# A change to a kernel

A Trainium2 kernel in raw Bass. Each change is traced through the code before it is run; then its result is given, and at the end why.

## The inputs

From the reference program:

~~~python
kernel_name = 'mk_adaln_d1_jaxref_r8_66064e'
_drawn_inputs = setup_inputs
def setup_inputs(seed: int=0):
    np.random.seed(seed)
    _w = jnp.asarray
    def _L0_attn_setup():
        import jax, jax.numpy as jnp
        import numpy as np
        H = 16
        def _split_heads(t):
            B, N, D = t.shape
            return t.reshape(B, N, H, D // H).transpose(0, 2, 1, 3)
        key = jax.random.key(seed)
        ks = jax.random.split(key, 9)
        B, N, D = (4, 512, 128)
        mk = lambda k, shape: jax.random.normal(k, shape, dtype=jnp.float32) * 0.02
        return {'x': jax.random.normal(ks[0], (B, N, D), dtype=jnp.float32), 'Wq': mk(ks[1], (D, D)), 'bq': mk(ks[2], (D,)), 'Wk': mk(ks[3], (D, D)), 'bk': mk(ks[4], (D,)), 'Wv': mk(ks[5], (D, D)), 'bv': mk(ks[6], (D,)), 'Wo': mk(ks[7], (D, D)), 'bo': mk(ks[8], (D,))}
    _L0_attn_in = _L0_attn_setup()
    def _L0_ffn_setup():
        import jax, jax.numpy as jnp
        import numpy as np
        D = 128
        E = 8
        K = 2
        DF = 512
        B, S = (2, 256)
        EPS_LN = 1e-05
        EPS_TOPK = 1e-08
        def _xavier(key, shape, fan_in, fan_out, dtype=jnp.float32):
            bound = float(np.sqrt(6.0 / (fan_in + fan_out)))
            return jax.random.uniform(key, shape, dtype, -bound, bound)
        key = jax.random.key(seed)
        kx, kg, k1, k2 = jax.random.split(key, 4)
        return {'x': jax.random.normal(kx, (B, S, D), jnp.float32), 'gamma': jnp.ones((D,), jnp.float32), 'beta': jnp.zeros((D,), jnp.float32), 'Wg': _xavier(kg, (E, D), D, E), 'bg': jnp.zeros((E,), jnp.float32), 'W1': _xavier(k1, (E, DF, D), D, DF), 'b1': jnp.zeros((E, DF), jnp.float32), 'W2': _xavier(k2, (E, D, DF), DF, D), 'b2': jnp.zeros((E, D), jnp.float32)}
    _L0_ffn_in = _L0_ffn_setup()
    _L0_c = _w((lambda *s: np.random.randn(*s).astype(np.float32) * 0.05)(8, 128))
    _L0_wmod = _w((lambda *s: np.random.randn(*s).astype(np.float32) * 0.05)(128, 6 * 128) * 128 ** (-0.5))
    _d = {'L0_attn_x': _L0_attn_in['x'], 'L0_attn_Wq': _L0_attn_in['Wq'], 'L0_attn_bq': _L0_attn_in['bq'], 'L0_attn_Wk': _L0_attn_in['Wk'], 'L0_attn_bk': _L0_attn_in['bk'], 'L0_attn_Wv': _L0_attn_in['Wv'], 'L0_attn_bv': _L0_attn_in['bv'], 'L0_attn_Wo': _L0_attn_in['Wo'], 'L0_attn_bo': _L0_attn_in['bo'], 'L0_ffn_gamma': _L0_ffn_in['gamma'], 'L0_ffn_beta': _L0_ffn_in['beta'], 'L0_ffn_Wg': _L0_ffn_in['Wg'], 'L0_ffn_bg': _L0_ffn_in['bg'], 'L0_ffn_W1': _L0_ffn_in['W1'], 'L0_ffn_b1': _L0_ffn_in['b1'], 'L0_ffn_W2': _L0_ffn_in['W2'], 'L0_ffn_b2': _L0_ffn_in['b2'], 'L0_c': _L0_c, 'L0_wmod': _L0_wmod}
    _x0 = _d['L0_attn_x']
    _d['L0_attn_x'] = jax.random.normal(jax.random.fold_in(jax.random.key(seed), 1), (8, 512, 128), dtype=_x0.dtype)
    del _x0
    return _d
def setup_inputs(seed=0):
    import zlib
    import numpy as np
    out = dict(_drawn_inputs(seed))
    spreads = {'L0_ffn_gamma': (1.0, 0.2),
     'L0_ffn_beta': (0.0, 0.307),
     'L0_ffn_bg': (0.0, 0.529),
     'L0_ffn_b1': (0.0, 0.526),
     'L0_ffn_b2': (0.0, 0.432)}
    factors = {'L0_attn_Wq': 8.0,
     'L0_attn_bq': 8.0,
     'L0_attn_Wv': 8.0,
     'L0_attn_bv': 8.0,
     'L0_attn_Wo': 8.0,
     'L0_attn_bo': 8.0}
    for name, (base, spread) in spreads.items():
        noise = np.random.default_rng([zlib.crc32(name.encode()), seed]).standard_normal(out[name].shape)
        drawn = base * np.exp(spread * noise) if base else spread * noise
        out[name] = jnp.asarray(drawn.astype(out[name].dtype))
    for name, factor in factors.items():
        out[name] = (out[name] * factor).astype(out[name].dtype)
    return out
~~~

## The kernel

This version passes the check below.

~~~python
from contextlib import ExitStack
import concourse.bass as bass
from concourse import mybir
F32 = mybir.dt.float32
F32R = mybir.dt.float32r
ACT = mybir.ActivationFunctionType
ALU = mybir.AluOpType
AX = mybir.AxisListType
P = 128
NB = 8
NJ = 4
TOK = P * NJ
G = 4
NG = NB // G
HEADS, DH = 16, 8
E = 8
CH = 4
NCH = E * CH
LAG = 3
RING = 4
LEAD = 6
STAGES = 30
STEPS = (NB - 1) * LEAD + STAGES
B_STEP = (NB - 1) * LEAD + 16
EARLY = 1
GATES_STEP = (G - 1) * LEAD + STAGES - 1
EPS_LN = 1e-5
EPS_TOPK = 1e-8
S_QK = (DH ** 0.5) ** (-0.25)
ds = bass.ds
def adaln_block(nc, x, wqv, wo, bqv, bo, gb, wg, bg, w12, b1, b2, c_t, wmod, mod_dram, w_dram, out):
    with ExitStack() as ctx:
        def sb(name, shape, dt=F32):
            return ctx.enter_context(nc.sbuf_tensor(name, shape, dt))
        names = {}
        def sem(name):
            names[name] = ctx.enter_context(nc.semaphore(name))
            return names[name]
        X = sb("X", [P, NB * TOK])
        WH = sb("WH", [P, 2 * E * 512], F32R)
        WL = sb("WL", [P, 2 * E * 512], F32R)
        XH = sb("XH", [P, NB * TOK], F32R)
        XL = sb("XL", [P, NB * TOK], F32R)
        ROWS = sb("ROWS", [P, NB, 5, P])
        HH = sb("HH", [P, RING, TOK], F32R)
        HL = sb("HL", [P, RING, TOK], F32R)
        STAGE = sb("STAGE", [P, 2, 512])
        WQV = sb("WQV", [P, 2, P])
        WO = sb("WO", [P, P])
        WG = sb("WG", [P, E])
        B1 = sb("B1", [P, NCH])
        B2 = sb("B2", [P, E])
        GB = sb("GB", [P, 2])
        BQV = sb("BQV", [64, 2, P], F32R)
        ONESR = sb("ONESR", [P, P], F32R)
        BG = sb("BG", [1, E])
        CT = sb("CT", [P, NB])
        SIL = sb("SIL", [P, 4, NB])
        MODT = sb("MODT", [P, 2, NB])
        IDENT = sb("IDENT", [P, P])
        HMASK = sb("HMASK", [P, HEADS, DH])
        NHALF = sb("NHALF", [P, NJ])
        RANK = sb("RANK", [P, E])
        ST = sb("ST", [P, 3, NB * NJ, 6])
        MV = sb("MV", [P, 3, NB * NJ, 2])
        VE = sb("VE", [P, 3, NB * NJ])
        RSTD = sb("RSTD", [P, 3, NB * NJ])
        NMR = sb("NMR", [P, 3, NB * NJ])
        SM = sb("SM", [P, 2, 3, HEADS * NJ])
        CTX = sb("CTX", [P, G, P])
        RDEN = sb("RDEN", [P, 2, G])
        MS = CTX
        GT = sb("GT", [P, 5, G * NJ, E])
        GS = sb("GS", [P, 8, G * NJ])
        WT = sb("WT", [P, P])
        ARENA = sb("ARENA", [P, 5 * G * TOK])
        def area(k):
            return ARENA[:, k * G * TOK:(k + 1) * G * TOK].rearrange("p (i n) -> p i n", i=G)
        XN, HT, V, EX, PR = (area(k) for k in range(5))
        WMOD = ARENA[:, 4 * G * TOK:4 * G * TOK + 6 * P]
        MOD8 = ARENA[0:NB, 4 * G * TOK + 6 * P:4 * G * TOK + 11 * P].rearrange("p (r n) -> p r n", r=5)
        MAG8 = ARENA[0:NB, 3 * G * TOK:3 * G * TOK + 6 * P].rearrange("p (k r n) -> p k r n", k=3, r=2)
        BRAW = ARENA[0:64, 3 * G * TOK + 6 * P:3 * G * TOK + 8 * P].rearrange("p (k n) -> p k n", k=2)
        BO = ARENA[0:NB, 3 * G * TOK + 8 * P:3 * G * TOK + 9 * P]
        ONES = ARENA[:, 3 * G * TOK + 9 * P:3 * G * TOK + 10 * P]
        HF = HT
        ACC, YW, YT, OT = (XN[:, k, :] for k in range(4))
        WB = ARENA[:, 3 * G * TOK:3 * G * TOK + E * TOK].rearrange("p (e n) -> p e n", e=E)
        bank = [ctx.enter_context(nc.psum_tensor(f"bank{k}", [P, 512], F32)) for k in range(8)]
        ld_x = [sem(f"ld_x{b}") for b in range(NB)]
        ld_mod, ld_qv, ld_small, ld_rows = sem("ld_mod"), sem("ld_qv"), sem("ld_small"), sem("ld_rows")
        ld_w = [sem("ld_w0"), sem("ld_w1")]
        s_const, s_pc, s_zero, s_es, s_sil, s_bqv, s_modp, s_modt, s_mod8p, s_mod8, s_dset, st_mod = (
            sem(n) for n in ("s_const", "s_pc", "s_zero", "s_es", "s_sil", "s_bqv", "s_modp", "s_modt", "s_mod8p",
                             "s_mod8", "s_dset", "st_mod"))
        (s_st, s_mv, s_ve, s_rstd) = ([sem(f"{n}{k}") for k in range(3)] for n in ("s_st", "s_mv", "s_ve", "s_rstd"))
        s_nmr = {k: sem(f"s_nmr{k}") for k in (0, 2)}
        (s_xn1, s_xg, s_xn1t, s_h1, s_q, s_v, s_mx, s_qs, s_vc, s_e, s_sm, s_rc, s_p, s_kx, s_pt, s_ptc, s_ctx, s_ct,
         s_m, s_ms, s_att, s_x1, s_xn2, s_t2, s_h2, s_xn3, s_xn3t, s_xf, s_xh, s_xl, s_lg, s_wt, s_wtc,
         s_r1, s_res) = (sem(n) for n in (
             "s_xn1", "s_xg", "s_xn1t", "s_h1", "s_q", "s_v", "s_mx", "s_qs", "s_vc", "s_e", "s_sm", "s_rc", "s_p",
             "s_kx", "s_pt", "s_ptc", "s_ctx", "s_ct", "s_m", "s_ms", "s_att", "s_x1", "s_xn2", "s_t2", "s_h2",
             "s_xn3", "s_xn3t", "s_xf", "s_xh", "s_xl", "s_lg", "s_wt", "s_wtc", "s_r1", "s_res"))
        s_qc, s_top, s_gz, s_gez, s_gate, s_w = sem("s_qc"), sem("s_top"), sem("s_gz"), sem("s_gez"), sem("s_gate"), sem("s_w")
        s_wh, s_wl = sem("s_wh"), sem("s_wl")
        st_w = [sem("st_w0"), sem("st_w1")]
        s_pre, s_gelu, s_hl, s_used, s_yread, s_acc, s_yt, s_ytt, s_o1, s_res2, st_out = (
            sem(n) for n in ("s_pre", "s_gelu", "s_hl", "s_used", "s_yread", "s_acc", "s_yt", "s_ytt", "s_o1",
                             "s_res2", "st_out"))
        ld_wb = [sem(f"ld_wb{e}") for e in range(E)]
        block = ctx.enter_context(nc.Block())
        x_p = x.rearrange("b (p j) d -> p b (j d)", j=NJ)
        out_p = out.rearrange("b (p j) d -> p b (j d)", j=NJ)
        heads = "p (m k) -> p m k"
        def tok(t, j):
            return t[:, j * P:(j + 1) * P]
        def per_token(t):
            return t.rearrange("p (j d) -> p j d", j=NJ)
        def at_step(t, engine_stages):
            for b in range(NB):
                stage = engine_stages.get(t - b * LEAD)
                if stage is not None:
                    stage(b)
        def first_statistics(t):
            return [t + 1] if t < NB - 1 else []
        def early_chunks(t):
            return range(EARLY * (t - B_STEP), EARLY * (t - B_STEP + 1)) if t >= B_STEP else range(0)
        LATE = EARLY * (STEPS - B_STEP)
        def weights_of_step(t):
            k = (t - 12) // 2
            return [k] if (t - 12) % 2 == 0 and 0 <= k < 2 * E else []
        def xs(b):
            return slice(b * TOK, (b + 1) * TOK)
        @block.sync
        def _(sp):
            sp.dma_start(CT[:], c_t).then_inc(ld_mod, 16)
            sp.dma_start(WMOD, wmod).then_inc(ld_mod, 16)
            for b in range(NB):
                sp.dma_start(X[:, b * TOK:(b + 1) * TOK], x_p[:, b, :]).then_inc(ld_x[b], 16)
            def weight_load(k):
                if k >= 2:
                    sp.wait_ge(s_wl, k - 1)
                sp.dma_start(STAGE[:, k % 2, :], w12[:, k * 512:(k + 1) * 512]).then_inc(ld_w[k % 2], 16)
            def gates_load(e):
                sp.dma_start(per_token(WB[:, e, :]), w_dram[0:1, :, e, :].to_broadcast([P, NJ, P])).then_inc(ld_wb[e], 16)
            weight_load(0)
            weight_load(1)
            sp.wait_ge(s_mod8, 1)
            sp.dma_start(mod_dram, MOD8[:]).then_inc(st_mod, 16)
            sp.wait_ge(st_mod, 16)
            sp.dma_start(ROWS[:], mod_dram.unsqueeze(0).to_broadcast([P, NB, 5, P])).then_inc(ld_rows, 16)
            for k in range(2, 2 * E):
                weight_load(k)
            sp.wait_ge(st_w[0], 16)
            sp.wait_ge(s_ct, NB)
            for e in range(E // 2):
                gates_load(e)
            sp.wait_ge(s_lg, NB)
            sp.wait_ge(s_xl, NB)
            for e in range(E // 2, E):
                gates_load(e)
            sp.wait_ge(st_w[1], 16)
            with sp.Fori(1, NB) as b:
                for e in range(E):
                    sp.wait_ge(s_yread, (b - 1) * E + e + 1)
                    sp.dma_start(per_token(WB[:, e, :]),
                                 w_dram[ds(b, 1), :, e, :].to_broadcast([P, NJ, P])).then_inc(ld_wb[e], 16)
                    if e == 3:
                        sp.wait_ge(s_res2, b)
                        sp.dma_start(out_p[:, ds(b - 1, 1), :], X[:, ds((b - 1) * TOK, TOK)]).then_inc(st_out, 16)
            sp.wait_ge(s_res2, NB)
            sp.dma_start(out_p[:, NB - 1, :], X[:, (NB - 1) * TOK:NB * TOK]).then_inc(st_out, 16)
            sp.wait_ge(st_out, 16 * NB)
        @block.gpsimd
        def _(pool):
            pl = nc.gpsimd
            pl.memset(IDENT[:], 0.0).then_inc(s_pc, 1)
            pl.memset(HMASK[:], S_QK * S_QK).then_inc(s_pc, 1)
            pl.memset(NHALF[:], -0.5).then_inc(s_pc, 1)
            pl.memset(ONES[:], 1.0).then_inc(s_const, 1)
            pool.wait_ge(s_pc, 3)
            pl.affine_select(out=IDENT[:], in_=IDENT[:], compare_op=ALU.not_equal, fill=1.0, base=0,
                             pattern=[[-1, P]], channel_multiplier=1).then_inc(s_const, 1)
            pl.affine_select(out=HMASK[:], in_=HMASK[:], compare_op=ALU.is_ge, fill=0.0, base=0,
                             pattern=[[-DH, HEADS], [0, DH]], channel_multiplier=1).then_inc(s_pc, 1)
            pool.wait_ge(s_pc, 4)
            pl.affine_select(out=HMASK[:], in_=HMASK[:], compare_op=ALU.is_ge, fill=0.0, base=DH - 1,
                             pattern=[[DH, HEADS], [0, DH]], channel_multiplier=-1).then_inc(s_const, 1)
            def rstd(k, b):
                at = slice(b * NJ, (b + 1) * NJ)
                pool.wait_ge(s_mv[k], b + 1)
                pl.tensor_scalar(VE[:, k, at], MV[:, k, at, 1], EPS_LN, None, ALU.add).then_inc(s_ve[k], 1)
                pool.wait_ge(s_ve[k], b + 1)
                pl.tensor_tensor(RSTD[:, k, at], VE[:, k, at], NHALF[:], ALU.pow).then_inc(s_rstd[k], 1)
            def weight_lo(k):
                pool.wait_ge(s_wh, k + 1)
                at = slice(k * 512, (k + 1) * 512)
                pl.tensor_tensor(WL[:, at], STAGE[:, k % 2, :], WH[:, at].bitcast(F32), ALU.subtract).then_inc(s_wl, 1)
            def first_norm(b):
                rstd(0, b)
            def add_bias(b):
                if b == 0:
                    pool.wait_ge(ld_rows, 16)
                xb = per_token(X[:, xs(b)])
                pool.wait_ge(s_xn1, b + 1)
                pl.tensor_tensor(xb, xb, ROWS[:, b:b + 1, 4, :].to_broadcast([P, NJ, P]), ALU.add).then_inc(s_xg, 1)
            def second_norm(b):
                rstd(1, b)
            def scale_norm(b):
                pool.wait_ge(s_xn2, b + 1)
                pl.tensor_tensor(per_token(V[:, b % G, :]), per_token(XN[:, b % G, :]),
                                 ROWS[:, b:b + 1, 2, :].to_broadcast([P, NJ, P]), ALU.mult).then_inc(s_t2, 1)
            def third_norm(b):
                rstd(2, b)
            def residual(b):
                h2 = per_token(V[:, b % G, :])
                pool.wait_ge(s_xn3, b + 1)
                pl.tensor_tensor(h2, h2, ROWS[:, b:b + 1, 3, :].to_broadcast([P, NJ, P]), ALU.mult).then_inc(s_r1, 1)
                pool.wait_ge(s_r1, b + 1)
                pl.tensor_tensor(X[:, xs(b)], X[:, xs(b)], V[:, b % G, :], ALU.add).then_inc(s_res, 1)
            stages = {10: add_bias, 17: second_norm, 19: scale_norm, 21: third_norm, 26: residual}
            first_norm(0)
            for t in range(STEPS):
                at_step(t, stages)
                for b in first_statistics(t):
                    first_norm(b)
                for k in weights_of_step(t):
                    weight_lo(k)
        @block.scalar
        def _(act):
            act.dma_start(WQV[:], wqv).then_inc(ld_qv, 16)
            act.wait_ge(s_zero, 1)
            for part in (0, 32):
                act.dma_start(BRAW[part:part + 1, :, :], bqv).then_inc(ld_qv, 16)
            act.wait_ge(ld_mod, 32)
            nc.scalar.activation(SIL[:, 0, :], CT[:], ACT.Exp, scale=-1.0).then_inc(s_es, 1)
            for dst, src in ((WO[:], wo), (WG[:], wg), (B1[:], b1), (B2[:], b2), (GB[:], gb),
                             (BO[:], bo.to_broadcast([NB, P])), (BG[:], bg)):
                act.dma_start(dst, src).then_inc(ld_small, 16)
            def norm(k, b, src, done):
                act.wait_ge(s_nmr[k], b + 1)
                for j in range(NJ):
                    a = b * NJ + j
                    last = nc.scalar.activation(tok(XN[:, b % G, :], j), tok(src, j), ACT.Identity,
                                                bias=NMR[:, k, a:a + 1], scale=RSTD[:, k, a:a + 1])
                last.then_inc(done, 1)
            def weight_hi(k):
                act.wait_ge(ld_w[k % 2], (k // 2 + 1) * 16)
                nc.scalar.activation(WH[:, k * 512:(k + 1) * 512], STAGE[:, k % 2, :], ACT.Copy).then_inc(s_wh, 1)
            def gates_store(g):
                act.wait_ge(s_wt, g + 1)
                if g > 0:
                    act.wait_ge(st_w[g - 1], 16)
                nc.scalar.activation(WT[:], bank[7][:, 0:P], ACT.Copy).then_inc(s_wtc, 1)
                act.wait_ge(s_wtc, g + 1)
                act.dma_start(w_dram[g * G:(g + 1) * G].rearrange("b j e p -> (b j e) p"), WT[:]).then_inc(st_w[g], 16)
            def first_norm(b):
                if b >= G:
                    act.wait_ge(s_xn3t, b - G + 1)
                norm(0, b, X[:, xs(b)], s_xn1)
            def modulate(b):
                if b == 0:
                    act.wait_ge(s_modt, 1)
                act.wait_ge(s_xn1t, b + 1)
                nc.scalar.activation(HT[:, b % G, :], bank[0][:], ACT.Identity, bias=MODT[:, 1, b:b + 1],
                                     scale=MODT[:, 0, b:b + 1]).then_inc(s_h1, 1)
            def exponentials(b):
                act.wait_ge(s_v, b + 1)
                if b >= G:
                    act.wait_ge(s_res, b - G + 1)
                nc.scalar.activation(V[:, b % G, :], bank[4][:], ACT.Copy).then_inc(s_vc, 1)
                act.wait_ge(s_qs, b + 1)
                nc.scalar.activation(EX[:, b % G, :], EX[:, b % G, :], ACT.Exp).then_inc(s_e, 1)
            def keys(b):
                act.wait_ge(s_p, b + 1)
                nc.scalar.activation(EX[:, b % G, :], PR[:, b % G, :], ACT.Exp, scale=S_QK).then_inc(s_kx, 1)
            def queries(b):
                act.wait_ge(s_pt, b + 1)
                nc.scalar.activation(HT[:, b % G, :], bank[3][:], ACT.Copy).then_inc(s_qc, 1)
                act.wait_ge(s_qc, b + 1)
                nc.scalar.activation(bank[3][:], bank[3][:], ACT.Exp, scale=S_QK,
                                     accum_out=RDEN[:, 0, b % G:b % G + 1]).then_inc(s_ptc, 1)
            def third_norm(b):
                norm(2, b, V[:, b % G, :], s_xn3)
            def experts_input(b):
                if b == 0:
                    act.wait_ge(ld_small, 112)
                act.wait_ge(s_xn3t, b + 1)
                nc.scalar.activation(PR[:, b % G, :], bank[7][:], ACT.Identity,
                                     bias=GB[:, 1:2], scale=GB[:, 0:1]).then_inc(s_xf, 1)
                act.wait_ge(s_xf, b + 1)
                nc.scalar.activation(XH[:, xs(b)], PR[:, b % G, :], ACT.Copy).then_inc(s_xh, 1)
            def gates_exp(g):
                act.wait_ge(s_gz, (g + 1) * G)
                nc.scalar.activation(GT[:, 1, :, :], GT[:, 0, :, :], ACT.Exp).then_inc(s_gez, 1)
            def gelus(b, chunks, first):
                for n in chunks:
                    slot = n % RING
                    done = b * NCH + n
                    act.wait_ge(s_pre, done + 1)
                    if not (first and n < RING):
                        act.wait_ge(s_used, done - RING + 1)
                    if first and n == 0:
                        act.wait_ge(s_att, NB)
                    nc.scalar.activation(HF[:, slot, :], bank[slot][:], ACT.Gelu, bias=B1[:, n:n + 1])
                    nc.scalar.activation(HH[:, slot, :], bank[slot][:], ACT.Gelu,
                                         bias=B1[:, n:n + 1]).then_inc(s_gelu, 1)
                    if first and n == LATE + 1:
                        gates_exp(NG - 1)
                    if first and n == LATE + 15:
                        gates_store(NG - 1)
            stages = {3: first_norm, 5: modulate, 8: exponentials, 10: keys, 11: queries, 24: third_norm,
                      26: experts_input}
            for t in range(STEPS):
                at_step(t, stages)
                if t == GATES_STEP:
                    gates_exp(0)
                if t == GATES_STEP + 7:
                    gates_store(0)
                for k in weights_of_step(t):
                    weight_hi(k)
                gelus(0, early_chunks(t), True)
            gelus(0, range(LATE, NCH), True)
            with act.Fori(1, NB) as b:
                gelus(b, range(NCH), False)
        @block.tensor
        def _(pe):
            mm = nc.tensor.matmul
            pe.wait_ge(ld_mod, 32)
            pe.wait_ge(s_sil, 1)
            for k, col in ((0, 1), (1, 0)):
                last = mm(bank[0][:, k * NB:(k + 1) * NB], WMOD[:, col * P:(col + 1) * P], SIL[:, 3, :],
                          start=True, stop=True)
            last.then_inc(s_modp, 1)
            mm(bank[2][0:NB, :], SIL[:, 3, :], WMOD[:, 2 * P:6 * P], start=True, stop=True).then_inc(s_mod8p, 1)
            pe.wait_ge(s_const, 3)
            pe.wait_ge(s_modt, 1)
            def transposes(dst, src):
                for j in range(NJ):
                    last = nc.tensor.transpose(tok(dst, j), tok(src, j), IDENT[:])
                return last
            def gates_transpose(g):
                pe.wait_ge(s_w, g + 1)
                pe.wait_ge(s_gz, G + 1 if g == 0 else NB)
                nc.tensor.transpose(bank[7][:, 0:P], GT[:, 4, :, :].rearrange("p a e -> p (a e)"),
                                    IDENT[:]).then_inc(s_wt, 1)
            def transpose_first_norm(b):
                pe.wait_ge(s_xn1, b + 1)
                if b > 0:
                    pe.wait_ge(s_h1, b)
                transposes(bank[0], XN[:, b % G, :]).then_inc(s_xn1t, 1)
            def project(b):
                if b == 0:
                    pe.wait_ge(s_mod8, 1)
                    pe.wait_ge(s_bqv, 2)
                    pe.wait_ge(ld_qv, 48)
                pe.wait_ge(s_h1, b + 1)
                for k, done, read in ((0, s_q, s_qs), (1, s_v, s_vc)):
                    acc = bank[2 + 2 * k]
                    if b > 0:
                        pe.wait_ge(read, b)
                    mm(acc[:], ONESR[0:64, :], BQV[:, k:k + 1, :].to_broadcast([64, NJ, P]),
                       start=True, stop=False, skip_group_check=True)
                    for j in range(NJ):
                        last = mm(tok(acc, j), tok(HT[:, b % G, :], j), WQV[:, k, :], start=False,
                                  stop=(j == NJ - 1), skip_group_check=True)
                    last.then_inc(done, 1)
            def transpose_softmax(b):
                pe.wait_ge(s_p, b + 1)
                if b > 0:
                    pe.wait_ge(s_ptc, b)
                transposes(bank[3], PR[:, b % G, :]).then_inc(s_pt, 1)
            def contexts(b):
                pe.wait_ge(s_kx, b + 1)
                pe.wait_ge(s_vc, b + 1)
                if b > 0:
                    pe.wait_ge(s_ct, b)
                for j in range(NJ):
                    last = mm(bank[1][:, 0:P], tok(V[:, b % G, :], j), tok(EX[:, b % G, :], j), start=(j == 0),
                              stop=(j == NJ - 1))
                last.then_inc(s_ctx, 1)
            def context_wo(b):
                if b == 0:
                    pe.wait_ge(ld_small, 112)
                pe.wait_ge(s_ct, b + 1)
                if b > 0:
                    pe.wait_ge(s_ms, b)
                mm(bank[5][:, 0:P], CTX[:, b % G, :], WO[:], start=True, stop=True).then_inc(s_m, 1)
            def attend(b):
                pe.wait_ge(s_ms, b + 1)
                pe.wait_ge(s_ptc, b + 1)
                if b > 0:
                    pe.wait_ge(s_x1, b)
                for j in range(NJ):
                    last = mm(tok(bank[6], j), tok(HT[:, b % G, :], j), MS[:, b % G, :], start=True, stop=True)
                last.then_inc(s_att, 1)
            def transpose_third_norm(b):
                pe.wait_ge(s_xn3, b + 1)
                if b > 0:
                    pe.wait_ge(s_gz, b)
                if b == G + 1:
                    pe.wait_ge(s_wtc, 1)
                transposes(bank[7], XN[:, b % G, :]).then_inc(s_xn3t, 1)
            def logits(b):
                pe.wait_ge(s_xf, b + 1)
                mm(bank[7][:, 0:NJ * E], ONESR[0:1, :].bitcast(F32), BG[:].unsqueeze(1).to_broadcast([1, NJ, E]),
                   start=True, stop=False, skip_group_check=True)
                for j in range(NJ):
                    last = mm(bank[7][:, j * E:(j + 1) * E], tok(PR[:, b % G, :], j), WG[:], start=False,
                              stop=(j == NJ - 1), skip_group_check=True)
                last.then_inc(s_lg, 1)
            def first_product(b, n, first):
                done = b * NCH + n
                e, c = n // CH, n % CH
                if first and n == 0:
                    pe.wait_ge(s_xl, 1)
                if first and c == 0:
                    pe.wait_ge(s_wl, 2 * (e + 1))
                if not (first and n < RING):
                    pe.wait_ge(s_gelu, done - RING + 1)
                w = slice(e * 1024 + c * P, e * 1024 + (c + 1) * P)
                at = ds(b * TOK, TOK)
                mm(bank[n % RING][:], WH[:, w], XH[:, at], start=True, stop=False)
                mm(bank[n % RING][:], WH[:, w], XL[:, at], start=False, stop=False)
                mm(bank[n % RING][:], WL[:, w], XH[:, at], start=False, stop=True).then_inc(s_pre, 1)
            def second_product(b, n, first):
                done = b * NCH + n
                e, c, slot = n // CH, n % CH, n % RING
                y = bank[4 + e % 2]
                if c == 0 and not (first and e < 2):
                    pe.wait_ge(s_yread, b * E + e - 1)
                w = slice(e * 1024 + 512 + c * P, e * 1024 + 512 + (c + 1) * P)
                pe.wait_ge(s_gelu, done + 1)
                mm(y[:], WH[:, w], HH[:, slot, :], start=(c == 0), stop=False)
                mm(y[:], WL[:, w], HH[:, slot, :], start=False, stop=False)
                pe.wait_ge(s_hl, done + 1)
                mm(y[:], WH[:, w], HL[:, slot, :], start=False, stop=(c == CH - 1)).then_inc(s_used, 1)
            def output_transposes(b):
                pe.wait_ge(s_yt, b + 1)
                transposes(bank[6], YT).then_inc(s_ytt, 1)
            def experts(b, chunks, first):
                for n in chunks:
                    first_product(b, n, first)
                    if n >= LAG:
                        second_product(b, n - LAG, first)
                    elif not first:
                        second_product(b - 1, n - LAG + NCH, False)
                    if n == 7 and not first:
                        output_transposes(b - 1)
                    if first and n == LATE + 13:
                        gates_transpose(NG - 1)
            stages = {4: transpose_first_norm, 6: project, 10: transpose_softmax, 11: contexts, 13: context_wo,
                      15: attend, 25: transpose_third_norm, 27: logits}
            for t in range(STEPS):
                at_step(t, stages)
                if t == GATES_STEP + 6:
                    gates_transpose(0)
                experts(0, early_chunks(t), True)
            experts(0, range(LATE, NCH), True)
            pe.wait_ge(s_xl, NB)
            with pe.Fori(1, NB) as b:
                experts(b, range(NCH), False)
            for n in range(NCH - LAG, NCH):
                second_product(NB - 1, n, False)
            output_transposes(NB - 1)
        @block.vector
        def _(dve):
            v = nc.vector
            v.memset(BRAW[:], 0.0).then_inc(s_zero, 1)
            for e in range(E):
                last = v.memset(RANK[:, e:e + 1], float(E - e))
            last.then_inc(s_dset, 1)
            dve.wait_ge(s_es, 1)
            dve.wait_ge(ld_mod, 32)
            v.tensor_scalar(SIL[:, 1, :], SIL[:, 0, :], 1.0, None, ALU.add).then_inc(s_dset, 1)
            dve.wait_ge(s_dset, 2)
            v.reciprocal(SIL[:, 2, :], SIL[:, 1, :]).then_inc(s_dset, 1)
            dve.wait_ge(s_dset, 3)
            v.tensor_tensor(SIL[:, 3, :], CT[:], SIL[:, 2, :], ALU.mult).then_inc(s_sil, 1)
            def stats(k, b, src):
                for j in range(NJ):
                    last = v.bn_stats(ST[:, k, b * NJ + j, :], tok(src, j))
                last.then_inc(s_st[k], 1)
                dve.wait_ge(s_st[k], b + 1)
                for j in range(NJ):
                    last = v.bn_aggr(MV[:, k, b * NJ + j, :], ST[:, k, b * NJ + j, :])
                last.then_inc(s_mv[k], 1)
            def shift(k, b):
                at = slice(b * NJ, (b + 1) * NJ)
                dve.wait_ge(s_rstd[k], b + 1)
                v.scalar_tensor_tensor(out=NMR[:, k, at], in0=MV[:, k, at, 0], scalar=-1.0, in1=RSTD[:, k, at],
                                       op0=ALU.mult, op1=ALU.mult).then_inc(s_nmr[k], 1)
            def modulation_columns():
                dve.wait_ge(s_modp, 1)
                v.tensor_scalar(MODT[:, 0, :], bank[0][:, 0:NB], 1.0, None, ALU.add)
                v.tensor_copy(MODT[:, 1, :], bank[0][:, NB:2 * NB]).then_inc(s_modt, 1)
            def bias_split():
                dve.wait_ge(ld_qv, 48)
                dve.wait_ge(s_const, 1)
                v.tensor_copy(ONESR[:], ONES[:]).then_inc(s_bqv, 1)
                v.tensor_copy(BQV[:], BRAW[:]).then_inc(s_dset, 1)
                dve.wait_ge(s_dset, 4)
                v.tensor_tensor(BQV[32:64, :, :], BRAW[32:64, :, :], BQV[32:64, :, :].bitcast(F32),
                                ALU.subtract).then_inc(s_bqv, 1)
            def modulation_rows():
                dve.wait_ge(s_mod8p, 1)
                v.tensor_copy(MOD8[:, 0:4, :], bank[2][0:NB, :].rearrange("p (r n) -> p r n", r=4)).then_inc(s_dset, 1)
                dve.wait_ge(s_dset, 5)
                g8 = MOD8[:, 0:4:3, :]
                v.scalar_tensor_tensor(out=MAG8[:, 0, :, :], in0=g8, scalar=-1.0, in1=g8, op0=ALU.mult,
                                       op1=ALU.max).then_inc(s_dset, 1)
                v.tensor_scalar(MAG8[:, 1, :, :], g8, 0.0, 2.0, ALU.is_ge, ALU.mult).then_inc(s_dset, 1)
                v.tensor_scalar(MOD8[:, 2, :], MOD8[:, 2, :], 1.0, None, ALU.add).then_inc(s_dset, 1)
                dve.wait_ge(s_dset, 8)
                v.tensor_scalar(MAG8[:, 2, :, :], MAG8[:, 0, :, :], 0.25, None, ALU.max).then_inc(s_dset, 1)
                dve.wait_ge(s_dset, 9)
                v.scalar_tensor_tensor(out=g8, in0=MAG8[:, 1, :, :], scalar=1.0, in1=MAG8[:, 2, :, :],
                                       op0=ALU.subtract, op1=ALU.mult).then_inc(s_dset, 1)
                dve.wait_ge(s_dset, 10)
                dve.wait_ge(ld_small, 112)
                v.tensor_tensor(MOD8[:, 4, :], MOD8[:, 0, :], BO[:], ALU.mult).then_inc(s_mod8, 1)
            z, ez, first_hot, eq, rest = (GT[:, k, :, :] for k in range(5))
            pr, second_hot, w = ez, eq, rest
            top, total, inv, best, rank1, second, rank2, scale = (GS[:, k, :] for k in range(8))
            linked = [0]
            def wide(t):
                return t.unsqueeze(2).to_broadcast([P, G * NJ, E])
            def link(ins):
                linked[0] += 1
                ins.then_inc(s_gate, 1)
                dve.wait_ge(s_gate, linked[0])
            def gates_shift(b):
                at = slice(b % G * NJ, (b % G + 1) * NJ)
                dve.wait_ge(s_lg, b + 1)
                part = bank[7][:, 0:NJ * E].rearrange("p (a e) -> p a e", e=E)
                v.tensor_reduce(top[:, at], part, AX.X, ALU.max).then_inc(s_top, 1)
                dve.wait_ge(s_top, b + 1)
                if b >= G:
                    dve.wait_ge(s_gez, 1)
                v.tensor_tensor(z[:, at, :], part, top[:, at].unsqueeze(2).to_broadcast([P, NJ, E]),
                                ALU.subtract).then_inc(s_gz, 1)
            def gates_softmax(g):
                dve.wait_ge(s_gez, g + 1)
                link(v.tensor_reduce(total, ez, AX.X, ALU.add))
                link(v.reciprocal(inv, total))
                link(v.tensor_tensor(pr, ez, wide(inv), ALU.mult))
            def gates_first(g):
                link(v.tensor_reduce(best, pr, AX.X, ALU.max))
                link(v.tensor_tensor(eq, pr, wide(best), ALU.is_equal))
                link(v.tensor_tensor(eq, eq, RANK[:].unsqueeze(1).to_broadcast([P, G * NJ, E]), ALU.mult))
                link(v.tensor_reduce(rank1, eq, AX.X, ALU.max))
                link(v.tensor_tensor(first_hot, eq, wide(rank1), ALU.is_equal))
            def gates_second(g):
                if g > 0:
                    dve.wait_ge(s_wt, g)
                link(v.scalar_tensor_tensor(out=rest, in0=first_hot, scalar=-2.0, in1=pr, op0=ALU.mult, op1=ALU.add))
                link(v.tensor_reduce(second, rest, AX.X, ALU.max))
                link(v.tensor_tensor(eq, rest, wide(second), ALU.is_equal))
                link(v.tensor_tensor(eq, eq, RANK[:].unsqueeze(1).to_broadcast([P, G * NJ, E]), ALU.mult))
                link(v.tensor_reduce(rank2, eq, AX.X, ALU.max))
                link(v.tensor_tensor(second_hot, eq, wide(rank2), ALU.is_equal))
            def gates_scale(g):
                link(v.tensor_tensor(first_hot, first_hot, second_hot, ALU.add))
                link(v.tensor_tensor(scale, best, second, ALU.add))
                link(v.tensor_scalar(scale, scale, EPS_TOPK, None, ALU.add))
                link(v.reciprocal(scale, scale))
                link(v.tensor_tensor(w, pr, first_hot, ALU.mult))
                v.tensor_tensor(w, w, wide(scale), ALU.mult).then_inc(s_w, 1)
            def first_stats(b):
                dve.wait_ge(ld_x[b], 16)
                stats(0, b, X[:, xs(b)])
            def first_shift(b):
                shift(0, b)
            def head_maxima(b):
                q = bank[2][:].rearrange(heads, k=DH)
                dve.wait_ge(s_q, b + 1)
                v.tensor_reduce(SM[:, b % 2, 0, :], q, AX.X, ALU.max).then_inc(s_mx, 1)
                dve.wait_ge(s_mx, b + 1)
                v.tensor_tensor(EX[:, b % G, :].rearrange(heads, k=DH), q,
                                SM[:, b % 2, 0, :].unsqueeze(2).to_broadcast([P, HEADS * NJ, DH]),
                                ALU.subtract).then_inc(s_qs, 1)
            def head_softmax(b):
                ex = EX[:, b % G, :].rearrange(heads, k=DH)
                dve.wait_ge(s_e, b + 1)
                v.tensor_reduce(SM[:, b % 2, 1, :], ex, AX.X, ALU.add).then_inc(s_sm, 1)
                dve.wait_ge(s_sm, b + 1)
                if b >= 2:
                    dve.wait_ge(s_p, b - 1)
                v.reciprocal(SM[:, b % 2, 2, :], SM[:, b % 2, 1, :]).then_inc(s_rc, 1)
                dve.wait_ge(s_rc, b + 1)
                if b == 0:
                    dve.wait_ge(s_mod8p, 1)
                    dve.wait_ge(st_mod, 16)
                if b >= G:
                    dve.wait_ge(s_lg, b - G + 1)
                    dve.wait_ge(s_xl, b - G + 1)
                v.tensor_tensor(PR[:, b % G, :].rearrange(heads, k=DH), ex,
                                SM[:, b % 2, 2, :].unsqueeze(2).to_broadcast([P, HEADS * NJ, DH]),
                                ALU.mult).then_inc(s_p, 1)
            def mask_context(b):
                dve.wait_ge(s_ctx, b + 1)
                v.tensor_tensor(CTX[:, b % G, :], bank[1][:, 0:P], HMASK[:].rearrange("p m k -> p (m k)"), ALU.mult)
                dve.wait_ge(s_ptc, b + 1)
                v.reciprocal(RDEN[:, 1, b % G:b % G + 1], RDEN[:, 0, b % G:b % G + 1]).then_inc(s_ct, 1)
            def scale_context(b):
                if b == 0:
                    dve.wait_ge(ld_rows, 16)
                dve.wait_ge(s_m, b + 1)
                v.scalar_tensor_tensor(out=MS[:, b % G, :], in0=bank[5][:, 0:P], scalar=RDEN[:, 1, b % G:b % G + 1],
                                       in1=ROWS[:, b, 0, :], op0=ALU.mult, op1=ALU.mult).then_inc(s_ms, 1)
            def add_attention(b):
                dve.wait_ge(s_att, b + 1)
                dve.wait_ge(s_xg, b + 1)
                v.tensor_tensor(X[:, xs(b)], bank[6][:], X[:, xs(b)], ALU.add).then_inc(s_x1, 1)
                dve.wait_ge(s_x1, b + 1)
                stats(1, b, X[:, xs(b)])
            def second_norm(b):
                dve.wait_ge(s_rstd[1], b + 1)
                for j in range(NJ):
                    a = b * NJ + j
                    last = v.tensor_scalar(tok(XN[:, b % G, :], j), tok(X[:, xs(b)], j), MV[:, 1, a, 0:1],
                                           RSTD[:, 1, a:a + 1], ALU.subtract, ALU.mult)
                last.then_inc(s_xn2, 1)
            def shift_norm(b):
                h2 = per_token(V[:, b % G, :])
                dve.wait_ge(s_t2, b + 1)
                v.tensor_tensor(h2, h2, ROWS[:, b:b + 1, 1, :].to_broadcast([P, NJ, P]), ALU.add).then_inc(s_h2, 1)
                dve.wait_ge(s_h2, b + 1)
                stats(2, b, V[:, b % G, :])
            def third_shift(b):
                shift(2, b)
            def input_lo(b):
                dve.wait_ge(s_xh, b + 1)
                v.tensor_tensor(XL[:, xs(b)], PR[:, b % G, :], XH[:, xs(b)].bitcast(F32), ALU.subtract).then_inc(s_xl, 1)
                gates_shift(b)
            def lo(b, n, first):
                slot = n % RING
                done = b * NCH + n
                dve.wait_ge(s_gelu, done + 1)
                if not (first and n < RING):
                    dve.wait_ge(s_used, done - RING + 1)
                v.tensor_tensor(HL[:, slot, :], HF[:, slot, :], HH[:, slot, :].bitcast(F32),
                                ALU.subtract).then_inc(s_hl, 1)
            def gated(b, e, first=False):
                done = b * E + e
                dve.wait_ge(s_used, done * CH + CH)
                dve.wait_ge(ld_wb[e], (b + 1) * 16)
                y = bank[4 + e % 2][:]
                if first and e in (0, 1, E - 1):
                    dve.wait_ge(s_xn3t, (G + e + 1) if e < 2 else NB)
                v.scalar_tensor_tensor(out=ACC if e == 0 else YW, in0=y, scalar=B2[:, e:e + 1], in1=WB[:, e, :],
                                       op0=ALU.add, op1=ALU.mult).then_inc(s_yread, 1)
                if e == 0:
                    return
                dve.wait_ge(s_yread, done + 1)
                if e > 1:
                    dve.wait_ge(s_acc, b * (E - 2) + e - 1)
                if e < E - 1:
                    v.tensor_tensor(ACC, ACC, YW, ALU.add).then_inc(s_acc, 1)
                else:
                    v.tensor_tensor(YT, ACC, YW, ALU.add).then_inc(s_yt, 1)
            def result(b):
                dve.wait_ge(s_ytt, b + 1)
                v.tensor_tensor(OT.rearrange("p (j d) -> p j d", j=NJ), bank[6][:].rearrange("p (j d) -> p j d", j=NJ),
                                ROWS[:, ds(b, 1), 3, :].to_broadcast([P, NJ, P]), ALU.mult).then_inc(s_o1, 1)
                dve.wait_ge(s_o1, b + 1)
                xr = X[:, ds(b * TOK, TOK)]
                v.tensor_tensor(xr, xr, OT, ALU.add).then_inc(s_res2, 1)
            def experts(b, chunks, first):
                for n in chunks:
                    lo(b, n, first)
                    if n % CH == 2 and n > CH:
                        gated(b, n // CH - 1, first)
                    if n == 2 and not first:
                        gated(b - 1, E - 1)
                    if n == 11 and not first:
                        result(b - 1)
                    if first and n == LATE + 4:
                        gates_softmax(NG - 1)
                    if first and n == LATE + 6:
                        gates_first(NG - 1)
                    if first and n == LATE + 8:
                        gates_second(NG - 1)
                    if first and n == LATE + 10:
                        gates_scale(NG - 1)
            stages = {2: first_shift, 7: head_maxima, 9: head_softmax, 12: mask_context,
                      14: scale_context, 16: add_attention, 18: second_norm, 20: shift_norm, 22: third_shift,
                      29: input_lo}
            gates_parts = (gates_softmax, gates_first, gates_second, gates_scale)
            first_stats(0)
            for t in range(STEPS):
                at_step(t, stages)
                for b in first_statistics(t):
                    first_stats(b)
                if t == 2:
                    modulation_columns()
                if t == 3:
                    bias_split()
                if t == 4:
                    modulation_rows()
                if 0 < t - GATES_STEP <= 4:
                    gates_parts[t - GATES_STEP - 1](0)
                experts(0, early_chunks(t), True)
            experts(0, range(LATE, NCH), True)
            dve.wait_ge(s_res, NB)
            with dve.Fori(1, NB) as b:
                experts(b, range(NCH), False)
            gated(NB - 1, E - 1)
            result(NB - 1)
def kernel(**inputs):
    import numpy as _np
    import concourse.bacc as _bacc
    from concourse.bass_utils import run_bass_kernel_spmd as _run
    a = {k: _np.asarray(v) for k, v in inputs.items()}
    d, e, f = P, E, CH * P
    w1 = a["L0_ffn_W1"].transpose(2, 0, 1)
    w2 = a["L0_ffn_W2"].transpose(0, 2, 1).reshape(e, CH, P, d).transpose(2, 0, 1, 3).reshape(P, e, CH * d)
    arrays = {
        "x": a["L0_attn_x"],
        "wqv": _np.stack([a["L0_attn_Wq"], a["L0_attn_Wv"]], axis=1), "wo": a["L0_attn_Wo"],
        "bqv": _np.stack([a["L0_attn_bq"], a["L0_attn_bv"]])[None], "bo": a["L0_attn_bo"].reshape(1, d),
        "gb": _np.stack([a["L0_ffn_gamma"], a["L0_ffn_beta"]], axis=1),
        "wg": a["L0_ffn_Wg"].T, "bg": a["L0_ffn_bg"].reshape(1, e),
        "w12": _np.stack([w1, w2], axis=2).reshape(P, 2 * e * f),
        "b1": a["L0_ffn_b1"].reshape(e * CH, P).T, "b2": a["L0_ffn_b2"].T,
        "c_t": a["L0_c"].T, "wmod": a["L0_wmod"],
    }
    arrays = {k: _np.ascontiguousarray(v) for k, v in arrays.items()}
    nc = _bacc.Bacc("TRN2", target_bir_lowering=False, num_devices=1)
    args = {k: nc.dram_tensor(k, v.shape, F32, kind="ExternalInput").ap() for k, v in arrays.items()}
    mod_dram = nc.dram_tensor("mod_dram", (NB, 5, P), F32).ap()
    w_dram = nc.dram_tensor("w_dram", (NB, NJ, E, P), F32).ap()
    out = nc.dram_tensor("out", (NB, TOK, P), F32, kind="ExternalOutput").ap()
    adaln_block(nc, mod_dram=mod_dram, w_dram=w_dram, out=out, **args)
    r = _run(nc, [arrays], core_ids=[0])
    return r.results[0]["out"]
~~~

## The check

Each version is built for the chip and then run in the instruction-level simulator with its race detector on. The run must end, and the outputs must be finite and agree with the reference within bounds. A version can fail by a data race, a semaphore race, a deadlock, NaN or inf, wrong values, a read of memory that it has not written, or a refusal by the build. The simulator fills memory that was never written with NaN and refuses most reads of bytes that still belong to an earlier tile.

## Change 1, to the kernel above

~~~diff
--- before.py
+++ after.py
@@ -19,7 +19,7 @@
 LAG = 3
 RING = 4
 LEAD = 6
-STAGES = 30
+STAGES = 27
 STEPS = (NB - 1) * LEAD + STAGES
 B_STEP = (NB - 1) * LEAD + 16
 EARLY = 1
@@ -96,10 +96,10 @@
         (s_st, s_mv, s_ve, s_rstd) = ([sem(f"{n}{k}") for k in range(3)] for n in ("s_st", "s_mv", "s_ve", "s_rstd"))
         s_nmr = {k: sem(f"s_nmr{k}") for k in (0, 2)}
         (s_xn1, s_xg, s_xn1t, s_h1, s_q, s_v, s_mx, s_qs, s_vc, s_e, s_sm, s_rc, s_p, s_kx, s_pt, s_ptc, s_ctx, s_ct,
-         s_m, s_ms, s_att, s_x1, s_xn2, s_t2, s_h2, s_xn3, s_xn3t, s_xf, s_xh, s_xl, s_lg, s_wt, s_wtc,
+         s_m, s_ms, s_att, s_x1, s_cen, s_h2, s_xn3, s_xn3t, s_xf, s_xh, s_xl, s_lg, s_wt, s_wtc,
          s_r1, s_res) = (sem(n) for n in (
              "s_xn1", "s_xg", "s_xn1t", "s_h1", "s_q", "s_v", "s_mx", "s_qs", "s_vc", "s_e", "s_sm", "s_rc", "s_p",
-             "s_kx", "s_pt", "s_ptc", "s_ctx", "s_ct", "s_m", "s_ms", "s_att", "s_x1", "s_xn2", "s_t2", "s_h2",
+             "s_kx", "s_pt", "s_ptc", "s_ctx", "s_ct", "s_m", "s_ms", "s_att", "s_x1", "s_cen", "s_h2",
              "s_xn3", "s_xn3t", "s_xf", "s_xh", "s_xl", "s_lg", "s_wt", "s_wtc", "s_r1", "s_res"))
         s_qc, s_top, s_gz, s_gez, s_gate, s_w = sem("s_qc"), sem("s_top"), sem("s_gz"), sem("s_gez"), sem("s_gate"), sem("s_w")
         s_wh, s_wl = sem("s_wh"), sem("s_wl")
@@ -127,8 +127,8 @@
             return range(EARLY * (t - B_STEP), EARLY * (t - B_STEP + 1)) if t >= B_STEP else range(0)
         LATE = EARLY * (STEPS - B_STEP)
         def weights_of_step(t):
-            k = (t - 12) // 2
-            return [k] if (t - 12) % 2 == 0 and 0 <= k < 2 * E else []
+            k = (t - 9) // 4
+            return [k] if (t - 9) % 4 == 0 and 0 <= k < 2 * E else []
         def xs(b):
             return slice(b * TOK, (b + 1) * TOK)
         @block.sync
@@ -206,10 +206,6 @@
                 pl.tensor_tensor(xb, xb, ROWS[:, b:b + 1, 4, :].to_broadcast([P, NJ, P]), ALU.add).then_inc(s_xg, 1)
             def second_norm(b):
                 rstd(1, b)
-            def scale_norm(b):
-                pool.wait_ge(s_xn2, b + 1)
-                pl.tensor_tensor(per_token(V[:, b % G, :]), per_token(XN[:, b % G, :]),
-                                 ROWS[:, b:b + 1, 2, :].to_broadcast([P, NJ, P]), ALU.mult).then_inc(s_t2, 1)
             def third_norm(b):
                 rstd(2, b)
             def residual(b):
@@ -218,7 +214,7 @@
                 pl.tensor_tensor(h2, h2, ROWS[:, b:b + 1, 3, :].to_broadcast([P, NJ, P]), ALU.mult).then_inc(s_r1, 1)
                 pool.wait_ge(s_r1, b + 1)
                 pl.tensor_tensor(X[:, xs(b)], X[:, xs(b)], V[:, b % G, :], ALU.add).then_inc(s_res, 1)
-            stages = {10: add_bias, 17: second_norm, 19: scale_norm, 21: third_norm, 26: residual}
+            stages = {10: add_bias, 17: second_norm, 19: third_norm, 24: residual}
             first_norm(0)
             for t in range(STEPS):
                 at_step(t, stages)
@@ -309,8 +305,8 @@
                         gates_exp(NG - 1)
                     if first and n == LATE + 15:
                         gates_store(NG - 1)
-            stages = {3: first_norm, 5: modulate, 8: exponentials, 10: keys, 11: queries, 24: third_norm,
-                      26: experts_input}
+            stages = {3: first_norm, 5: modulate, 8: exponentials, 10: keys, 11: queries, 22: third_norm,
+                      24: experts_input}
             for t in range(STEPS):
                 at_step(t, stages)
                 if t == GATES_STEP:
@@ -450,7 +446,7 @@
                     if first and n == LATE + 13:
                         gates_transpose(NG - 1)
             stages = {4: transpose_first_norm, 6: project, 10: transpose_softmax, 11: contexts, 13: context_wo,
-                      15: attend, 25: transpose_third_norm, 27: logits}
+                      15: attend, 23: transpose_third_norm, 25: logits}
             for t in range(STEPS):
                 at_step(t, stages)
                 if t == GATES_STEP + 6:
@@ -614,17 +610,20 @@
                 v.tensor_tensor(X[:, xs(b)], bank[6][:], X[:, xs(b)], ALU.add).then_inc(s_x1, 1)
                 dve.wait_ge(s_x1, b + 1)
                 stats(1, b, X[:, xs(b)])
+            def center(b):
+                for j in range(NJ):
+                    v.scalar_tensor_tensor(out=tok(V[:, b % G, :], j), in0=tok(X[:, xs(b)], j),
+                                           scalar=MV[:, 1, b * NJ + j, 0:1], in1=ROWS[:, b, 2, :],
+                                           op0=ALU.subtract, op1=ALU.mult).then_inc(s_cen, 1)
             def second_norm(b):
                 dve.wait_ge(s_rstd[1], b + 1)
+                dve.wait_ge(s_cen, (b + 1) * NJ)
                 for j in range(NJ):
                     a = b * NJ + j
-                    last = v.tensor_scalar(tok(XN[:, b % G, :], j), tok(X[:, xs(b)], j), MV[:, 1, a, 0:1],
-                                           RSTD[:, 1, a:a + 1], ALU.subtract, ALU.mult)
-                last.then_inc(s_xn2, 1)
-            def shift_norm(b):
-                h2 = per_token(V[:, b % G, :])
-                dve.wait_ge(s_t2, b + 1)
-                v.tensor_tensor(h2, h2, ROWS[:, b:b + 1, 1, :].to_broadcast([P, NJ, P]), ALU.add).then_inc(s_h2, 1)
+                    last = v.scalar_tensor_tensor(out=tok(V[:, b % G, :], j), in0=tok(V[:, b % G, :], j),
+                                                  scalar=RSTD[:, 1, a:a + 1], in1=ROWS[:, b, 1, :],
+                                                  op0=ALU.mult, op1=ALU.add)
+                last.then_inc(s_h2, 1)
                 dve.wait_ge(s_h2, b + 1)
                 stats(2, b, V[:, b % G, :])
             def third_shift(b):
@@ -684,8 +683,8 @@
                     if first and n == LATE + 10:
                         gates_scale(NG - 1)
             stages = {2: first_shift, 7: head_maxima, 9: head_softmax, 12: mask_context,
-                      14: scale_context, 16: add_attention, 18: second_norm, 20: shift_norm, 22: third_shift,
-                      29: input_lo}
+                      14: scale_context, 16: add_attention, 17: center, 18: second_norm, 20: third_shift,
+                      26: input_lo}
             gates_parts = (gates_softmax, gates_first, gates_second, gates_scale)
             first_stats(0)
             for t in range(STEPS):
~~~

### Trace

1. The hunks, in order.
- `STAGES` goes 30 to 27. `STEPS` = 42+27 = 69 (was 72), `B_STEP` stays 58, `LATE` = 11 (was 14), `GATES_STEP` = 18+26 = 44 (was 47).
- Semaphores `s_xn2` and `s_t2` go, `s_cen` comes; both name lists change.
- `weights_of_step`: k = (t-9)//4 on steps with (t-9)%4 == 0. This touches STAGE, WH, WL, `s_wh`, `s_wl`.
- Pool: `scale_norm` removed, `third_norm` at 19, `residual` at 24.
- Scalar: `third_norm` at 22, `experts_input` at 24.
- Tensor: `transpose_third_norm` at 23, `logits` at 25 (bank 7).
- Vector: new `center` at 17 (reads X, MV, ROWS row 2, writes V). `second_norm` becomes an in-place multiply-add on V with ROWS row 1, plus stats(2). `shift_norm` goes, `third_shift` moves to 20, `input_lo` to 26.

2. Name lists. Tuple and strings both lose `s_xn2`, `s_t2` and gain `s_cen` between `s_x1` and `s_h2`. Positions agree. The only users of the removed names were `scale_norm`, the old `second_norm` and `shift_norm`, all gone.

3. Step ranges. The highest stage is 26, and batch 7 reaches it at t = 42+26 = 68, the last value of `range(69)`. All batches finish every stage.

4. Weights. k=0 falls at t=9, k=1 at 13, k=7 at 37, k=14 at 9+56 = 65, k=15 at 9+60 = 69. Does step 69 run? `for t in range(STEPS)` stops at 68 on both `act` and `pool`. `weight_hi(15)` and `weight_lo(15)` are never emitted, and no other line calls them. `s_wl` therefore ends at 15.

5. Who needs the sixteenth? `first_product` has `if first and c == 0: pe.wait_ge(s_wl, 2 * (e + 1))`. For e=7 (n=28, in the late chunks) that is 16. The count stays at 15, so PE stops there for ever. Before that, sp's `weight_load(15)` waits `s_wl` >= 14, which is met. e=0 (t=58) needs 2, e=1 (t=62) needs 4, e=2 (t=66) needs 6, all met. The hang is certain if execution reaches n=28 of batch 0.

6. `center`, operand by operand. V: the earlier writer is the scalar Copy (`s_vc`), the earlier reader PE in `contexts`. DVE waited `s_ctx` in `mask_context(b)`, and PE had waited `s_vc` before that. Overwriting V is ordered. ROWS: DVE waited `ld_rows` in `scale_context(0)`. X: `dve.wait_ge(s_x1, b + 1)` in `add_attention` covers the sum that DVE wrote.

7. MV. The writer is `v.bn_aggr(MV[:, k, b * NJ + j, :], ...)` in `stats(1, b, ...)`, whose last instruction increments `s_mv[1]`. The reader is `scalar=MV[:, 1, b * NJ + j, 0:1]`. Does DVE wait between them? `stats` waits `s_st[1]` before the four aggregates and nothing after. In the old code the reader was `second_norm`, behind `dve.wait_ge(s_rstd[1], b + 1)`. That increment comes from pool after pool waited `s_mv[1]`, so it proved the aggregates complete. `center` has no such wait in front; `s_rstd[1]` is waited only one stage later.

8. Can another DVE wait stand between by chance? Batch 0: `add_attention(0)` at t=16. At t=16 batch 1 is at 10 and batch 2 at 4, neither a DVE stage. `first_statistics(16)` is empty, and `modulation_*` and `bias_split` ran at 2 to 4. At t=17 batch 0 is at 17, batch 1 at 11, batch 2 at 5: `center(0)` is the next DVE instruction. Batch 1: stats at t=22, `center(1)` at 23, with batch 0 at 22 and 23, which no longer hold a stage. Batch 7: stats at t=58, where `experts(0, [0])` then runs `lo` with waits on `s_gelu`. These concern other engines' events and do not name `s_mv`. For batch 0 the stream is four aggregates, then four `center` instructions, with no wait between them.

9. Does queue order suffice? The Trainium skill, VectorE page, says the DRAIN does not make a same-engine read after write safe: a `[P,1]` statistic used as the following op's scalar operand was read stale, and a semaphore or one intervening DVE op removed it. Here the distance is four instructions for each j, so stale silicon data is less certain, but an access ordered by no semaphore remains. The kernel itself guards distant same-engine hazards: `dve.wait_ge(s_p, b - 1)` before rewriting SM of b-2, and `act.wait_ge(s_qc, b + 1)` before overwriting bank 3. A detector that goes by semaphores finds bn_aggr against `center` unordered at batch 0.

10. `second_norm`. `center` increments `s_cen` four times per batch, and the wait is (b+1)*4: 4, 8, ..., 32. In-place V read and write is ordered by it. MV is no longer read here. All four outputs precede `s_h2`, which is waited before stats(2). Operands are SBUF tensors starting at partition 0 with a `[P,1]` scalar, legal for the engine.

11. Removed writer of XN. After the first norm, XN is next written by the scalar `norm(2, ...)`. PE's first transposes of XN were passed through `s_xn1t`, which scalar waited in `modulate`. Ordered. V written by `second_norm` is read by scalar behind `s_nmr[2]`, and DVE waited `s_h2` before that chain.

12. Residual. Pool writes X after `s_xn3`. `center` reads of X finished before the `s_cen` wait, and the chain through `s_nmr[2]` and `s_xn3` orders pool behind them. V reuse at b+4 is behind `s_res`.

13. Bank 7 and gates. `logits(4)` is at t=49, `gates_transpose(0)` at t=50 waits `s_gz` >= 5, and `input_lo(4)` runs on DVE at t=50. `transpose_third_norm(5)` at t=53 waits `s_wtc` >= 1. `gates_exp(0)` at t=44 waits `s_gz` >= 4, given by `input_lo(3)` at t=44. `gates_scale(0)` is at t=48. No cycle. Late parts sit at n=12 (exp, scalar), 15 to 21 (vector), 24 (transpose), 26 (store), all below 32.

14. Early experts. XN reuse: `gated(0, 0)` at n=6, t=64, waits `s_xn3t` >= 5 (PE at t=47), and e=1 at t=68 waits 6 (t=53). Both fit.

15. Ranking. Two faults stand. The MV read in `center(0)`, with no wait since `bn_aggr`, occurs at step 17 on every schedule. The missing k=15 makes PE hang at n=28, far later. The race should be reported first. If same-engine pairs at this distance were tolerated, the hang would decide instead.

Verdict before the run: it fails with a data race (chance of passing: 2 in 100).

### Result

The version failed with a data race.

~~~text
RaceCondition: Single-core race (core 0)
READ(MV) without proper synchronization with prior op WRITE(MV) which is DVE instruction #110, but this READ is only synchronized with DVE instructions through #109.
Prior Instruction I-2316 : DVE BNStatsAggregate wait:S[s_st1]>=1 out=[dt.float32@MV_set+64:[[192, 128], [1, 2]]] in=[dt.float32@ST_set+192:[[576, 128], [1, 6]]] 
Current Instruction I-2320 : DVE TensorScalarPtr out=[dt.float32@ARENA_set+4096:[[10240, 128], [1, 128]]] in=[dt.float32@X_set:[[4096, 128], [1, 128]], dt.float32@MV_set+64:[[192, 128], [1, 1]], dt.float32@ROWS_set+256:[[5120, 128], [1, 128]]] op0=AluOpType.subtract reverse0=False op1=AluOpType.mult reverse1=False apply_transpose=False is_tensor_scalar_addr=False is_scalar_tensor_tensor=True is_tensor_tensor_scan=False negate_second_output=False  update:S[s_cen]++1
~~~

## Trying a fix

Steps 7 and 8 found this: DVE instruction #110 is I-2316, the first aggregate into `MV`; I-2320 is the first `center`, synchronised only through #109. A wait on `s_mv[1]` must precede `center`. The missing k=15 of steps 4 and 5 needs a start one step earlier.

~~~diff
--- before.py
+++ after.py
@@ -128,6 +128,6 @@
         LATE = EARLY * (STEPS - B_STEP)
         def weights_of_step(t):
-            k = (t - 9) // 4
-            return [k] if (t - 9) % 4 == 0 and 0 <= k < 2 * E else []
+            k = (t - 8) // 4
+            return [k] if (t - 8) % 4 == 0 and 0 <= k < 2 * E else []
         def xs(b):
             return slice(b * TOK, (b + 1) * TOK)
@@ -612,4 +612,5 @@
                 stats(1, b, X[:, xs(b)])
             def center(b):
+                dve.wait_ge(s_mv[1], b + 1)
                 for j in range(NJ):
                     v.scalar_tensor_tensor(out=tok(V[:, b % G, :], j), in0=tok(X[:, xs(b)], j),
~~~

The last aggregate of each batch raises `s_mv[1]` to b+1, so the new wait covers all four and is met without another engine. Weight 15 now falls at 8+60 = 68, the last step, and `s_wl` reaches 16. Its load needs `s_wl` >= 14, given at step 60, so no cycle shows. The remaining risk is an unordered access to V or bank 7 under the shorter schedule; the chains read through cleanly. Chance of passing: 92 in 100.

The patched version passed the check.

The run confirms that the two edits together pass; the patched version was not run on a chip. The patch cures the race with a semaphore order and gives up only the overlap of `center` with the last aggregates. No run tested the weight edit alone; k=15 at 68 has no step to spare. "the first aggregate into `MV`" is false: `stats(0, ...)` wrote `MV` earlier, and I-2316 is the first of `stats(1, 0, ...)`.

## Why change 1 failed

The deciding rule, as the message applies it, is that a same-engine read of a result needs a wait or an explicit drain behind the write; the last DVE wait, on `s_st[1]`, reaches only through the `bn_stats`. Before the change `dve.wait_ge(s_rstd[1], b + 1)` stood in front of the read of the mean.

On silicon, three ops lie between each aggregate and its reader in batch 0, so this pair probably reads correctly.

The trace in hindsight. Step 7 decided it, with step 8 showing that no DVE wait falls between `stats(1, 0, ...)` and `center(0)`.

Step 9 is false in one phrase: "distant same-engine hazards" does not fit `act.wait_ge(s_qc, b + 1)`. In `queries` the Copy that reads bank 3 and the Exp that overwrites it are adjacent. Only the `s_p` example is distant.

Step 15's doubt whether the checker tolerates this distance is settled: it does not. The hang of steps 4 and 5 recounts correctly, but no run showed it, since the race came first. The patched version lacks it.

To carry over. When a change moves the read of a value to an earlier stage of the engine that wrote it, as with the `bn_aggr` result here, check that a wait on the write's own semaphore, or on an increment ordered after the write, or an explicit drain behind the write, still precedes the read. When a change shortens a step count and spreads work over steps, compute the step of the last item against the end of the loop.
